# A change to a kernel

A Trainium2 kernel in raw Bass. Each change is traced through the code before it is run; then its result is given, and at the end why.

## The inputs

From the reference program:

~~~python
kernel_name = 'mk_decoder_postln_d1_seqx_r8_0eec67'
~~~

The reference program's inputs, by name, type and shape:

~~~text
x: float32 [1, 1024, 128]
ctx_1024: float32 [1, 6404, 128]
mask_Bx1xSxS2_fk0: float32 [1, 1, 1024, 6404]
L0_attn_wq: float32 [128, 128]
L0_attn_bq: float32 [128]
L0_attn_wk: float32 [128, 128]
L0_attn_bk: float32 [128]
L0_attn_wv: float32 [128, 128]
L0_attn_bv: float32 [128]
L0_attn_wo: float32 [128, 128]
L0_attn_bo: float32 [128]
L0_xattn_Wq: float32 [128, 128]
L0_xattn_bq: float32 [128]
L0_xattn_Wk: float32 [128, 128]
L0_xattn_bk: float32 [128]
L0_xattn_Wv: float32 [128, 128]
L0_xattn_bv: float32 [128]
L0_xattn_Wo: float32 [128, 128]
L0_xattn_bo: float32 [128]
L0_ffn_Wg: float32 [128, 8]
L0_ffn_W1: float32 [8, 128, 176]
L0_ffn_W2: float32 [8, 128, 176]
L0_ffn_W3: float32 [8, 176, 128]
L0_ffn_Ws1: float32 [128, 352]
L0_ffn_Ws2: float32 [128, 352]
L0_ffn_Ws3: float32 [352, 128]
~~~

## The kernel

This version passes the check below. Parts that the changes do not touch are left out, as marked.

~~~python
from contextlib import ExitStack
import numpy as np
import concourse.bass as bass
from concourse import mybir
F32 = mybir.dt.float32
BF16 = mybir.dt.bfloat16
I32 = mybir.dt.int32
ALU = mybir.AluOpType
ACT = mybir.ActivationFunctionType
AX = mybir.AxisListType
P = 128
BANK = 512
T = 1024
D = 128
H = 16
HD = D // H
PAIRS = H // 2
QT = T // P
HALVES = T // BANK
LC = 6404
NC_ = -(-LC // P)
LP = NC_ * P
CH = [(c, min(BANK, LP - c)) for c in range(0, LP, BANK)]
E, HE, HS = 8, 176, 352
HID = E * HE + HS
FCH = [(c, min(P, HID - c)) for c in range(0, HID, P)]
FORDER = [j for j, (c, _) in enumerate(FCH) if c >= E * HE] + [j for j, (c, _) in enumerate(FCH) if c < E * HE]
NEXP = sum(c < E * HE for c, _ in FCH)
SCALE = float(1.0 / np.sqrt(np.float32(HD)))
MASKED = -1.0e9
EPS = 1e-5
SPREAD = 60.0
VW = HD + 1
QPART = (0, 1, 2, 0, 1, 0)
KPART = (0, 0, 0, 1, 1, 2)
NTERM = len(QPART)
STACK = 64
SHIFT_ROW = NTERM * HD
MASK_ROW = SHIFT_ROW + 1
RING = 6
class Plan:
    def __init__(self, name, tiles, slots, causal):
        self.name, self.tiles, self.slots, self.causal = name, tiles, slots, causal
        self.width = tiles * P
        self.lag = slots - 1
        self.steps = [(a, kt) for a in range(2) for kt in range(tiles)]
        self.n = len(self.steps)
        self.ring = RING if self.n % RING == 0 else 4
        assert self.n % slots == 0 and self.n % self.ring == 0
        self.groups = [(a, list(range(k, min(k + 2, tiles)))) for a in range(2) for k in range(0, tiles, 2)]
        self.per_head = len(self.groups) // 2
    def group_of(self, s):
        a, kt = self.steps[s]
        return a * self.per_head + kt // 2
    def last_step(self, g):
        a, kts = self.groups[g]
        return a * self.tiles + kts[-1]
    def first_query(self, kt, half):
        return max(half * BANK, kt * P if self.causal else 0)
    def halves(self, kt):
        return [x for x in range(HALVES) if self.first_query(kt, x) < (x + 1) * BANK]
SELF = Plan("self", T // P, 2, True)
CROSS = Plan("cross", NC_, 3, False)
def build(nc, A, out):
    ctx = ExitStack()
    with ctx:
        def sb(name, shape, dt=F32):
            return ctx.enter_context(nc.sbuf_tensor(name, shape, dt))
        def dram(name, shape, dt):
            return nc.dram_tensor(name, shape, dt)
        sems = {}
        def sem(name):
            if name not in sems:
                sems[name] = ctx.enter_context(nc.semaphore(name))
            return sems[name]
        class Chain:
            def __init__(self, eng, name):
                self.eng, self.sem, self.n = eng, sem(name), 0
            def link(self, ins):
                self.n += 1
                ins.then_inc(self.sem, 1)
                self.eng.wait_ge(self.sem, self.n)
        ps = ctx.enter_context(nc.psum_tensor("ps", [P, 8, BANK], F32))
        flat = ps[:, :, :].rearrange("p b n -> p (b n)")
        region_k = sb("region_k", [P, LP])
        region_m = sb("region_m", [P, LP])
        ctxT = region_k
        kT_cross = region_m
        kst = {"cross": region_k[:, :].bitcast(BF16), "self": sb("kst_self", [P, 2 * T], BF16)[:, :]}
        qs = sb("qs", [P, H, T], BF16)
        ring = sb("ring", [P, RING, T])
# ... lines 92 to 94 left out
        PIECE = LP // PAIRS
# ... lines 96 to 135 left out
        MW = -(-LC // 8)
        MPIECES = [(c, min(MW, LC - c)) for c in range(0, LC, MW)]
        MCOLS = len(MPIECES)
        mchk = [kst["self"].bitcast(F32), yn[:, :, :].rearrange("p t c -> p (t c)")]
        row0 = region_m[:, 0:LC]
        qscr = {n: dram("qscr_" + n, [H, 3, HD, T], BF16) for n in ("self", "cross")}
        kscr = {"self": dram("kscr_self", [H, 3, HD, T], BF16), "cross": dram("kscr_cross", [H, 3, HD, LP], BF16)}
        sscr = {n: dram("sscr_" + n, [H, T], BF16) for n in ("self", "cross")}
        mscr = dram("mscr", [3, LP], BF16)
        oscr = {n: dram("oscr_" + n, [2, H, VW, T], F32) for n in ("self", "cross")}
        wscr = dram("wscr", [E, T], F32)
        kTscr = dram("kTscr", [P, LP], F32)
        block = ctx.enter_context(nc.Block())
        g = lambda pair, per, off: pair * per + off
# ... lines 150 to 155 left out
                slot = s % pl.slots
                if not (first and s < pl.slots):
                    pe.wait_ge(exped, g(p, pl.n, s - pl.slots + 1))
                if s == 0:
                    pe.wait_ge(k_loaded, g(p, 16 * NTERM, 16 * NTERM))
                keys = kst[n][:, bass.ds((p % 2) * pl.width + kt * P, P)]
                for x in pl.halves(kt):
                    q0 = pl.first_query(kt, x)
                    queries = lambda lo, hi: qs[:, bass.ds(2 * p + a, 1), lo:hi].rearrange("p h n -> p (h n)")
                    at = 2 * slot * BANK
                    if pl.causal and q0 == kt * P:
                        pe.matmul(flat[:, at + q0:at + q0 + P], identb[:, :], trib[:, :], start=True, stop=False)
                        last = pe.matmul(flat[:, at + q0:at + q0 + P], keys, queries(q0, q0 + P), start=False, stop=True)
                        q0 += P
                    if q0 < (x + 1) * BANK:
                        last = pe.matmul(flat[:, at + q0:at + (x + 1) * BANK], keys, queries(q0, (x + 1) * BANK),
                                         start=True, stop=True)
                last.then_inc(scored, 1)
            def values(p, first, gi):
                a, kts = pl.groups[gi]
                pe.wait_ge(exped, g(p, pl.n, pl.last_step(gi) + 1))
                if gi % pl.per_head == 0:
                    pe.wait_ge(vh_ready, g(p, 2, a + 1))
                    if not (first and a == 0):
                        pe.wait_ge(evicted, g(p, 4, 2 * a))
                for kt in kts:
                    for x in pl.halves(kt):
                        q0 = pl.first_query(kt, x)
                        row = 32 * (2 * (kt % 2) + x)
                        last = pe.matmul(ps[row:row + VW, 6 + x, q0 - x * BANK:BANK], vh[a][:, kt, :],
                                         ring[:, (a * pl.tiles + kt) % pl.ring, q0:(x + 1) * BANK],
                                         start=kt < 2, stop=pl.causal or kt + 2 >= pl.tiles, skip_group_check=True)
                last.then_inc(valued, 1)
            def pair(p, first):
                for s in range(pl.n):
                    scores(p, first, s)
                    for gi in range(len(pl.groups)):
                        at = pl.last_step(gi) + pl.lag
                        if at == s:
                            values(p, first, gi)
                        elif at == s + pl.n and not first:
                            values(p - 1, False, gi)
            pair(0, True)
            with pe.Fori(1, PAIRS) as p:
                pair(p, False)
            for gi in range(len(pl.groups)):
                if pl.last_step(gi) + pl.lag >= pl.n:
                    values(PAIRS - 1, False, gi)
        def exponentials(act, pl):
            n = pl.name
            scored, exped, valued = sem(n + "_scored"), sem(n + "_exped"), sem(n + "_valued")
            def pair(p, first):
                for s in range(pl.n):
                    a, kt = pl.steps[s]
                    slot, q0 = s % pl.slots, pl.first_query(kt, pl.halves(kt)[0])
                    before = s - pl.ring
                    if before >= 0:
                        act.wait_ge(valued, g(p, len(pl.groups), pl.group_of(before) + 1))
                    elif not first:
                        act.wait_ge(valued, g(p - 1, len(pl.groups), pl.group_of(before + pl.n) + 1))
                    act.wait_ge(scored, g(p, pl.n, s + 1))
                    act.activation(ring[:, s % pl.ring, q0:], flat[:, 2 * slot * BANK + q0:2 * (slot + 1) * BANK],
                                   ACT.Exp).then_inc(exped, 1)
            pair(0, True)
            with act.Fori(1, PAIRS) as p:
                pair(p, False)
        def evict(dve, pl, p, first, a):
            n = pl.name
            dve.wait_ge(sem(n + "_valued"), g(p, len(pl.groups), (a + 1) * pl.per_head))
            if not first:
                dve.wait_ge(sem(f"{n}_stored{a}"), g(p, 64, 0))
            for x in range(HALVES):
                dve.tensor_copy(oev[a][:, x, :], ps[:, 6 + x, :]).then_inc(sem(n + "_evicted"), 1)
        def head_values(pool, pl, then):
            n = pl.name
            def pair(p, first):
                for a in range(2):
                    if not first:
                        pool.wait_ge(sem(n + "_valued"), g(p - 1, len(pl.groups), (a + 1) * pl.per_head))
                    pool.tensor_copy(vh[a][:, 0:pl.tiles, :],
                                     vx[n][:, bass.ds(2 * p + a, 1), :, :].rearrange("p h t c -> p (h t) c"))\
                        .then_inc(sem(n + "_vh_ready"), 1)
                then(p, first)
            pair(0, True)
            with pool.Fori(1, PAIRS) as p:
                pair(p, False)
        def load_keys(sp, pl, p):
            n = pl.name
            for a in range(2):
                row = STACK * a
                for part in range(3):
                    terms = [i for i in range(NTERM) if KPART[i] == part]
                    src = kscr[n][bass.ds(2 * p + a, 1), part]
                    src = bass.AP(src.tensor, src.offset, [[0, len(terms)], [pl.width, HD], [1, pl.width]])
                    sp.dma_start(kst[n][row:row + HD * len(terms), bass.ds((p % 2) * pl.width, pl.width)], src)\
                        .then_inc(sem(n + "_k_loaded"), 16)
                    row += HD * len(terms)
        def store_heads(sp, pl):
            n = pl.name
            def pair(p, first, last):
                if not last:
                    if not first:
                        sp.wait_ge(sem(n + "_scored"), g(p, pl.n, 0))
                    sp.wait_ge(sem(n + "_k_loaded"), g(p, 16 * NTERM, 16 * NTERM))
                    load_keys(sp, pl, p + 1)
                for a in range(2):
                    sp.wait_ge(sem(n + "_evicted"), g(p, 4, 2 * a + 2))
                    for part in range(2):
                        for x in range(HALVES):
                            row = 32 * (2 * part + x)
                            sp.dma_start(oscr[n][part, bass.ds(2 * p + a, 1), :, x * BANK:(x + 1) * BANK]
                                         .rearrange("h c n -> (h c) n"), oev[a][row:row + VW, x, :])\
                                .then_inc(sem(f"{n}_stored{a}"), 16)
            pair(0, True, False)
            with sp.Fori(1, PAIRS - 1) as p:
                pair(p, False, False)
            pair(PAIRS - 1, False, True)
            for a in range(2):
                sp.wait_ge(sem(f"{n}_stored{a}"), g(PAIRS, 64, 0))
            for part in range(2):
                skip = P if pl.causal and part else 0
                for i, (row, step) in enumerate(((0, T), (HD, 0))):
                    src = bass.AP(oscr[n], (part * H * VW + row) * T + skip, [[VW * T, H], [step, HD], [1, T - skip]])
                    sp.dma_start(ring[:, 2 * i + part, skip:], src).then_inc(sem(n + "_gathered"), 16)
        def split(dve, ch, src, parts, tmp):
            ch.link(dve.tensor_copy(parts[0], src))
            ch.link(dve.tensor_tensor(tmp, src, parts[0], ALU.subtract))
            ch.link(dve.tensor_copy(parts[1], tmp))
            return dve.tensor_tensor(parts[2], tmp, parts[1], ALU.subtract)
        def queries_pe(pe, n, wq):
            for x in range(HALVES):
                last = pe.matmul(ps[:, x, :], wq[:, :], xT[:, x * BANK:(x + 1) * BANK], start=True, stop=True)
            last.then_inc(sem(n + "_q_projected"), 1)
        def bounds_pe(pe, n):
            for i in range(2):
                pe.wait_ge(sem(n + "_bound_terms"), i + 1)
                for x in range(HALVES):
                    last = pe.matmul(ps[0:H, 2 * i + x, :], hblk[:, :], ring[:, 2 * i, x * BANK:(x + 1) * BANK],
                                     start=True, stop=True)
                last.then_inc(sem(n + "_bounds"), 1)
        def queries_dve(dve, ch, n, bq):
            dve.wait_ge(sem(n + "_q_projected"), 1)
            ch.link(dve.tensor_scalar(qT[n][:, :], flat[:, 0:T], bq[:, :], SCALE, ALU.add, ALU.mult))
            split(dve, ch, qT[n][:, :], [qp[:, i, :] for i in range(3)], ring[:, 1, :]).then_inc(sem(n + "_q_split"), 1)
        def bounds_dve(dve, ch, n):
            q, kmax, kmin = qT[n][:, :], ext[n][:, 0:1], ext[n][:, 1:2]
            ch.link(dve.tensor_scalar(ring[:, 0, :], q, 0.0, kmax, ALU.max, ALU.mult))
            ch.link(dve.tensor_scalar(ring[:, 3, :], q, 0.0, kmin, ALU.min, ALU.mult))
            ch.link(dve.tensor_tensor(ring[:, 0, :], ring[:, 0, :], ring[:, 3, :], ALU.add))
            ch.link(dve.tensor_scalar(ring[:, 2, :], q, 0.0, kmin, ALU.max, ALU.mult))
            ch.link(dve.tensor_scalar(ring[:, 3, :], q, 0.0, kmax, ALU.min, ALU.mult))
            ch.link(dve.tensor_tensor(ring[:, 2, :], ring[:, 2, :], ring[:, 3, :], ALU.add))
            dve.tensor_tensor(ring[:, 2, :], ring[:, 0, :], ring[:, 2, :], ALU.subtract).then_inc(sem(n + "_bound_terms"), 2)
            dve.wait_ge(sem(n + "_bounds"), 1)
            dve.tensor_scalar(shift[:, :], flat[0:H, 0:T], -1.0, None, ALU.mult).then_inc(sem(n + "_shift"), 1)
            dve.wait_ge(sem(n + "_bounds"), 2)
            ch.link(dve.tensor_scalar(inr[:, :], flat[0:H, 2 * BANK:2 * BANK + T], SPREAD, None, ALU.is_le))
            dve.tensor_reduce(good[0:H, GOOD[n]:GOOD[n] + 1], inr[:, :], AX.X, ALU.add).then_inc(sem(n + "_ranged"), 1)
        def queries_sp(sp, n):
            sp.wait_ge(sem(n + "_q_split"), 1)
            for part in range(3):
                src = bass.AP(qscr[n], part * HD * T, [[3 * HD * T, H], [T, HD], [1, T]])
                sp.dma_start(src, qp[:, part, :]).then_inc(sem(n + "_q_stored"), 16)
            sp.wait_ge(sem(n + "_q_stored"), 48)
            if n == "self":
                sp.wait_ge(sem("stacks_cleared"), 3)
            for a in range(2):
                row, t = STACK * a, 0
                while t < NTERM:
                    m = 1
                    while t + m < NTERM and QPART[t + m] == QPART[t + m - 1] + 1:
                        m += 1
                    src = qscr[n][a:H:2, 0:m].rearrange("h r d n -> h (r d) n").rearrange("h r n -> r h n")
                    sp.dma_start(qs[row:row + m * HD, a:H:2, :], src).then_inc(sem(n + "_q_loaded"), 16)
                    row, t = row + m * HD, t + m
            sp.wait_ge(sem(n + "_shift"), 1)
            sp.dma_start(sscr[n][:, :], shift[:, :]).then_inc(sem(n + "_shift_stored"), 16)
            sp.wait_ge(sem(n + "_shift_stored"), 16)
            for a in range(2):
                row = STACK * a + SHIFT_ROW
                sp.dma_start(qs[row:row + 1, a:H:2, :], bass.AP(sscr[n], a * T, [[0, 1], [2 * T, PAIRS], [1, T]]))\
                    .then_inc(sem(n + "_q_loaded"), 16)
        QLOADS = 2 * 3 + 2
        LOADED = 4
        GOOD = {"self": 0, "cross": 1, "mask_sign": 2, "mask_rows": 4}
        HOLD = 2 * H * T + T * LC + LP
        def normalise_heads(dve, ch, n):
            dve.wait_ge(sem(n + "_gathered"), 64)
            ch.link(dve.tensor_tensor(ring[:, 2, :], ring[:, 2, :], ring[:, 3, :], ALU.add))
            ch.link(dve.reciprocal(ring[:, 2, :], ring[:, 2, :]))
            ch.link(dve.tensor_tensor(ring[:, 0, :], ring[:, 0, :], ring[:, 1, :], ALU.add))
            dve.tensor_tensor(ring[:, 0, :], ring[:, 0, :], ring[:, 2, :], ALU.mult).then_inc(sem(n + "_heads"), 1)
        def project_out(pe, n, wo, heads):
            pe.wait_ge(sem(n + "_heads"), 1)
            for t in range(QT):
                last = pe.matmul(ps[:, t // 4, t % 4 * P:(t % 4 + 1) * P], heads[:, t * P:(t + 1) * P], wo[:, :],
                                 start=True, stop=True)
            last.then_inc(sem(n + "_y"), 1)
        def norm_dve(dve, ch, n, dst):
            dve.wait_ge(sem(n + "_y"), 1)
            ch.link(dve.tensor_tensor(yn[:, :, :].rearrange("p t c -> p (t c)"), flat[:, 0:T],
                                      xn[:, :, :].rearrange("p t c -> p (t c)"), ALU.add))
            for t in range(QT):
                last = dve.bn_stats(st[:, t, :], yn[:, t, :])
            ch.link(last)
            for t in range(QT):
                last = dve.bn_aggr(mv[:, t, :], st[:, t, :])
            ch.link(last)
            dve.tensor_scalar(rstd[:, :], mv[:, :, 1], EPS, None, ALU.add).then_inc(sem(n + "_var"), 1)
            dve.wait_ge(sem(n + "_std"), 1)
            ch.link(dve.reciprocal(rstd[:, :], rstd[:, :]))
            for t in range(QT):
                dve.tensor_scalar(dst[:, t, :], yn[:, t, :], mv[:, t, 0:1], rstd[:, t:t + 1], ALU.subtract, ALU.mult)\
                    .then_inc(sem(n + "_normed"), 1)
        def norm_act(act, n):
            act.wait_ge(sem(n + "_var"), 1)
            act.activation(rstd[:, :], rstd[:, :], ACT.Sqrt).then_inc(sem(n + "_std"), 1)
        def turn_pe(pe, n, src):
            for t in range(QT):
                pe.wait_ge(sem(n + "_normed"), t + 1)
                last = pe.transpose(ps[:, 2 + t // 4, t % 4 * P:(t % 4 + 1) * P], src[:, t, :], ident[:, :])
            last.then_inc(sem(n + "_turned"), 1)
        def turn_dve(dve, n):
            dve.wait_ge(sem(n + "_turned"), 1)
            dve.tensor_copy(xT[:, :], flat[:, 2 * BANK:2 * BANK + T]).then_inc(sem(n + "_xT"), 1)
        srow = qs[:, :, :].rearrange("p h n -> p (h n)").bitcast(F32)
        mrow = [ring[:, :, :].rearrange("p s n -> p (s n)"), oev[0][:, :, :].rearrange("p x n -> p (x n)")]
        MR = RING * T
        heads_g = oev[1][:, :, :].rearrange("p x n -> p (x n)")
        probT = xT[:, :].rearrange("p (b n) -> p b n", b=2)
        qhead, orow = w["q1"], w["k1"]
        keys_of = {"gself": T, "gcross": LC}
        def key_chunks(n):
            return [(c, min(BANK, keys_of[n] - c)) for c in range(0, keys_of[n], BANK)]
        def key_groups(pl):
            return [list(range(k, min(k + 4, pl.tiles))) for k in range(0, pl.tiles, 4)]
        def general_pe(pe, n, pl, kT, q):
            chunks, groups = key_chunks(n), key_groups(pl)
            with pe.Fori(0, QT) as qt:
                with pe.Fori(0, H) as h:
                    it = qt * H + h
                    pe.wait_ge(sem(n + "_qhead"), it + 1)
                    for c, (k0, m) in enumerate(chunks):
                        if c >= 4:
                            pe.wait_ge(sem(n + "_masked"), it * len(chunks) + c - 3)
                        pe.matmul(ps[:, c % 4, 0:m], qhead[:, :], kT[:, k0:k0 + m], start=True, stop=True)\
                            .then_inc(sem(n + "_scored"), 1)
                    pe.wait_ge(sem(n + "_exped"), it + 1)
                    def turn(i):
                        if i >= 2:
                            pe.wait_ge(sem(n + "_probT"), it * len(groups) + i - 1)
                        for j, kt in enumerate(groups[i]):
                            last = pe.transpose(ps[:, 4 + i % 2, j * P:(j + 1) * P], srow[:, kt * P:(kt + 1) * P], ident[:, :])
                        last.then_inc(sem(n + "_turned_p"), 1)
                    turn(0)
                    for i, kts in enumerate(groups):
                        if i + 1 < len(groups):
                            turn(i + 1)
                        pe.wait_ge(sem(n + "_probT"), it * len(groups) + i + 1)
                        for j, kt in enumerate(kts):
                            last = pe.matmul(ps[:, 6, 0:HD], probT[:, i % 2, j * P:(j + 1) * P],
                                             vx[pl.name][:, bass.ds(h, 1), kt, 0:HD].rearrange("p h d -> p (h d)"),
                                             start=kt == 0, stop=kt == pl.tiles - 1)
                        last.then_inc(sem(n + "_summed"), 1)
                pe.wait_ge(sem(n + "_headed"), (qt + 1) * H)
                pe.transpose(ps[:, 7, 0:P], orow[:, :], ident[:, :]).then_inc(sem(n + "_turned_o"), 1)
        def general_act(act, n, pl):
            groups = key_groups(pl)
            with act.Fori(0, QT) as qt:
                with act.Fori(0, H) as h:
                    it = qt * H + h
                    act.wait_ge(sem(n + "_maxed"), it + 1)
                    act.activation(srow[:, 0:keys_of[n]], srow[:, 0:keys_of[n]], ACT.Exp, bias=stat[:, 1:2],
                                   accum_out=stat[:, 2:3]).then_inc(sem(n + "_exped"), 1)
                    for i, kts in enumerate(groups):
                        act.wait_ge(sem(n + "_turned_p"), it * len(groups) + i + 1)
                        if i >= 2:
                            act.wait_ge(sem(n + "_summed"), it * len(groups) + i - 1)
                        act.activation(probT[:, i % 2, 0:len(kts) * P], ps[:, 4 + i % 2, 0:len(kts) * P], ACT.Copy)\
                            .then_inc(sem(n + "_probT"), 1)
        def general_dve(dve, n, pl, q, factor):
            chunks, groups = key_chunks(n), key_groups(pl)
            with dve.Fori(0, QT) as qt:
                with dve.Fori(0, H) as h:
                    it = qt * H + h
                    dve.tensor_scalar(qhead[:, :], q[:, bass.ds(qt * P, P)], hblk[:, bass.ds(h, 1)], None, ALU.mult)\
                        .then_inc(sem(n + "_qhead"), 1)
                    dve.wait_ge(sem(n + "_mask_in"), (qt + 1) * 32)
                    for c, (k0, m) in enumerate(chunks):
                        mask = mrow[0][:, k0:k0 + m] if k0 < MR else mrow[1][:, k0 - MR:k0 - MR + m]
                        dve.wait_ge(sem(n + "_scored"), it * len(chunks) + c + 1)
                        dve.scalar_tensor_tensor(out=srow[:, k0:k0 + m], in0=mask, scalar=factor, in1=ps[:, c % 4, 0:m],
                                                 op0=ALU.mult, op1=ALU.add).then_inc(sem(n + "_masked"), 1)
                    dve.wait_ge(sem(n + "_masked"), (it + 1) * len(chunks))
                    dve.tensor_reduce(stat[:, 0:1], srow[:, 0:keys_of[n]], AX.X, ALU.max).then_inc(sem(n + "_max"), 1)
                    dve.wait_ge(sem(n + "_max"), it + 1)
                    dve.tensor_scalar(stat[:, 1:2], stat[:, 0:1], -1.0, None, ALU.mult).then_inc(sem(n + "_maxed"), 1)
                    dve.wait_ge(sem(n + "_exped"), it + 1)
                    dve.reciprocal(stat[:, 3:4], stat[:, 2:3]).then_inc(sem(n + "_inverse"), 1)
                    dve.wait_ge(sem(n + "_inverse"), it + 1)
                    dve.wait_ge(sem(n + "_summed"), (it + 1) * len(groups))
                    dve.tensor_scalar(orow[:, bass.ds(h * HD, HD)], ps[:, 6, 0:HD], stat[:, 3:4], None, ALU.mult)\
                        .then_inc(sem(n + "_headed"), 1)
                dve.wait_ge(sem(n + "_turned_o"), qt + 1)
                dve.tensor_copy(heads_g[:, bass.ds(qt * P, P)], ps[:, 7, 0:P]).then_inc(sem(n + "_heads_copied"), 1)
            dve.wait_ge(sem(n + "_heads_copied"), QT)
        def general_sp(sp, n, mask):
            wide = keys_of[n]
            cut = MR if wide > MR else wide // 2
            def load(qt):
                rows = mask[bass.ds(qt * P, P), :]
                second = mrow[1][:, 0:wide - cut] if wide > MR else mrow[0][:, cut:wide]
                sp.dma_start(mrow[0][:, 0:cut], rows[:, 0:cut]).then_inc(sem(n + "_mask_in"), 16)
                sp.dma_start(second, rows[:, cut:wide]).then_inc(sem(n + "_mask_in"), 16)
            load(0)
            with sp.Fori(1, QT) as qt:
                sp.wait_ge(sem(n + "_masked"), qt * H * len(key_chunks(n)))
                load(qt)
        def fast_failed(eng):
            eng.wait_ge(sem("flagged"), 1)
            return eng.value_load(flag[0:1, 0:1], min_val=0, max_val=1) != 0
        w1 = region_m[:, 0:HID]
        w2 = region_m[:, HID:2 * HID]
        w3 = region_m[:, 2 * HID:2 * HID + len(FCH) * D].rearrange("p (j c) -> p j c", c=D)
        wbc = [qs[:, :, :].rearrange("p h n -> p (h n)").bitcast(F32)[:, i * T:(i + 1) * T] for i in range(8)] + \
            [region_k[:, i * T:(i + 1) * T] for i in range(3)]
        WSEGS = sum((c + m - 1) // HE - c // HE + 1 for c, m in FCH[:NEXP])
        UNITS = [(j, x) for j in FORDER for x in range(HALVES)]
        def queries_sp_self(sp):
            sp.wait_ge(sem("self_k_split"), 1)
            for part in range(3):
                sp.dma_start(bass.AP(kscr["self"], part * HD * T, [[3 * HD * T, H], [T, HD], [1, T]]), kp_self[:, part, :])\
                    .then_inc(sem("self_k_stored"), 16)
            sp.wait_ge(sem("self_k_stored"), 48)
            sp.wait_ge(sem("stacks_cleared"), 3)
            for a in range(2):
                for b in range(2):
                    row = STACK * a + SHIFT_ROW
                    sp.dma_start(kst["self"][row:row + 1, b * T:(b + 1) * T], A["c_ones"][:, 0:T]).then_inc(sem("kfix_self"), 16)
            load_keys(sp, SELF, 0)
            queries_sp(sp, "self")
        def hbuf(i):
            return ring[:, i % 4, 0:BANK]
        @block.sync
        def _(sp):
            ld = lambda dst, src, s: sp.dma_start(dst, src).then_inc(sem(s), 16)
            ld(xT[:, :], A["xT"], "ld_xT")
            for n in ("q1", "k1", "v1"):
                ld(w[n][:, :], A["w_" + n], "ld_" + n)
            for n in ("q1", "k1"):
                ld(bcol[n][:, :], A["b_" + n], "ld_bcol")
            ld(brow["v1"][:, :], bass.AP(A["b_v1"].tensor, 0, [[0, P], [1, D]]), "ld_brow1")
            for i, n in enumerate(("hblk", "trib", "identb", "ident")):
                ld({"hblk": hblk, "trib": trib, "identb": identb, "ident": ident}[n][:, :], A["c_" + n], "ld_const")
            for n in ("k2", "v2"):
                ld(w[n][:, :], A["w_" + n], "ld_kv2")
            ld(bcol["k2"][:, :], A["b_k2"], "ld_kv2")
            ld(brow["v2"][:, :], bass.AP(A["b_v2"].tensor, 0, [[0, P], [1, D]]), "ld_kv2")
            queries_sp_self(sp)
            store_heads(sp, SELF)
            sp.wait_ge(sem("mask_split"), 1)
            for i in range(3):
                sp.dma_start(mscr[i, :].rearrange("(p j) -> p j", p=P), mkp[:, i, :]).then_inc(sem("mask_stored"), 16)
            sp.wait_ge(sem("k_stored"), 8 * 48)
            sp.wait_ge(sem("cross_cleared"), 1)
            sp.wait_ge(sem("mask_stored"), 48)
            for b in range(2):
                for a in range(2):
                    row = STACK * a + SHIFT_ROW
                    sp.dma_start(kst["cross"][row:row + 1, b * LP:(b + 1) * LP], A["c_ones"]).then_inc(sem("kfix_cross"), 16)
                    sp.dma_start(kst["cross"][row + 1:row + 4, b * LP:(b + 1) * LP], mscr[:, :]).then_inc(sem("kfix_cross"), 16)
            load_keys(sp, CROSS, 0)
            queries_sp(sp, "cross")
            store_heads(sp, CROSS)
            with sp.If(fast_failed(sp)):
                sp.dma_start(region_k[:, :], kTscr[:, :]).then_inc(sem("general_in"), 16)
                sp.dma_start(xn[:, :, :], A["x"][0].rearrange("(t p) c -> p t c", p=P)).then_inc(sem("general_in"), 16)
                general_sp(sp, "gself", A["c_causal"])
                sp.wait_ge(sem("gself_masked"), QT * H * len(key_chunks("gself")))
                general_sp(sp, "gcross", A["mask"])
            with sp.Else():
                sp.nop()
            sp.wait_ge(sem("wT_ready"), 1)
            sp.dma_start(wscr[:, :], wT[:, :]).then_inc(sem("w_stored"), 16)
            sp.wait_ge(sem("w_stored"), 16)
            for j, (c, m) in enumerate(FCH[:NEXP]):
                r = 0
                while r < m:
                    e = (c + r) // HE
                    k = min(m - r, (e + 1) * HE - c - r)
                    sp.dma_start(wbc[j][r:r + k, :], bass.AP(wscr, e * T, [[0, k], [1, T]])).then_inc(sem("w_spread"), 16)
                    r += k
            sp.wait_ge(sem("ffn_normed"), QT)
            sp.dma_start(out[0].rearrange("(t p) c -> p t c", p=P), yn[:, :, :]).then_inc(sem("stored"), 16)
            sp.wait_ge(sem("stored"), 16)
        @block.gpsimd
        def _(pool):
            ld = lambda dst, src, s: pool.dma_start(dst, src).then_inc(sem(s), 16)
            for i in range(0, len(CH), LOADED):
                c, m = CH[i][0], sum(m for _, m in CH[i:i + LOADED])
                ld(ctxT[:, c:c + m], A["ctxT"][:, c:c + m], f"ld_ctx{i // LOADED}")
            ld(mk[:, :], A["mask"][0, :].rearrange("(p j) -> p j", p=P), "ld_mk")
            ld(xn[:, :, :], A["x"][0].rearrange("(t p) c -> p t c", p=P), "ld_x")
            for n in ("o1", "q2", "o2"):
                ld(w[n][:, :], A["w_" + n], "ld_late")
            ld(bcol["q2"][:, :], A["b_q2"], "ld_late")
            for n in ("o1", "o2"):
                ld(brow[n][:, :], bass.AP(A["b_" + n].tensor, 0, [[0, P], [1, D]]), "ld_late")
            ld(wg[:, :], A["wg"], "ld_late")
            ld(tri8[:, :, :], bass.AP(A["c_tri8"].tensor, 0, [[0, P], [E, E], [1, E]]), "ld_late")
            pool.memset(kst["self"], 0.0).then_inc(sem("stacks_cleared"), 1)
            pool.memset(qs[:, :, :], 0.0).then_inc(sem("q_zeroed"), 1)
            pool.wait_ge(sem("q_zeroed"), 1)
            for a in range(2):
                r = STACK * a + 32
                pool.memset(qs[r:r + 32, a:H:2, :], 1.0).then_inc(sem("stacks_cleared"), 1)
                pool.wait_ge(sem("stacks_cleared"), a + 2)
            for i, n in enumerate(("self", "cross")):
                pool.memset(vx[n][:, :, :, HD:VW], 1.0).then_inc(sem("v_ones"), 1)
                pool.wait_ge(sem("v_ones"), i + 1)
            pool.wait_ge(sem("self_v_ready"), 1)
            pool.wait_ge(sem("k_evicted"), len(CH))
            pool.dma_start(kTscr[:, :], kT_cross[:, :]).then_inc(sem("kT_saved"), 16)
            def store_key_piece(p, first):
                pool.wait_ge(sem("k_split"), g(p, 1, 1))
                for part in range(3):
                    pool.dma_start(bass.AP(kscr["cross"], p * PIECE + part * HD * LP, [[3 * HD * LP, H], [LP, HD], [1, PIECE]]),
                                   kp[:, part, :]).then_inc(sem("k_stored"), 16)
            head_values(pool, SELF, store_key_piece)
            pool.wait_ge(sem("ctx_projected"), len(CH) * 2)
            pool.memset(region_k[:, :], 0.0).then_inc(sem("cross_cleared"), 1)
            pool.wait_ge(sem("k_stored"), PAIRS * 48)
            pool.wait_ge(sem("extrema"), 2 * PAIRS)
            pool.wait_ge(sem("kT_saved"), 16)
            ld(row0, bass.AP(A["mask"].tensor, 0, [[0, P], [1, LC]]), "ld_row0")
            pool.wait_ge(sem("cross_v_ready"), len(CH))
            pool.wait_ge(sem("self_valued"), g(PAIRS, len(SELF.groups), 0))
            def load_mask_rows(p, first):
                for j, (c, m) in enumerate(MPIECES):
                    if j >= 2 or not first:
                        pool.wait_ge(sem("checked"), g(p, MCOLS, j - 1))
                    pool.dma_start(mchk[j % 2][:, 0:m], A["mask"][bass.ds(p * P, P), c:c + m])\
                        .then_inc(sem(f"ld_mask{j % 2}"), 16)
            pool.wait_ge(sem("self_normed"), QT)
            head_values(pool, CROSS, load_mask_rows)
            pool.wait_ge(sem("checked"), MCOLS * PAIRS)
            for dst, src in ((w1, "w1"), (w2, "w2"), (w3, "w3")):
                ld(dst, A[src], "ld_ffn")
        @block.tensor
        def _(pe):
            pe.wait_ge(sem("ld_xT"), 16)
            pe.wait_ge(sem("ld_q1"), 16)
            queries_pe(pe, "self", w["q1"])
            pe.wait_ge(sem("ld_k1"), 16)
            for x in range(HALVES):
                last = pe.matmul(ps[:, 2 + x, :], w["k1"][:, :], xT[:, x * BANK:(x + 1) * BANK], start=True, stop=True)
            last.then_inc(sem("self_k_projected"), 1)
            pe.wait_ge(sem("ld_v1"), 16)
            for t in range(QT):
                last = pe.matmul(ps[:, 4 + t // 4, t % 4 * P:(t % 4 + 1) * P], xT[:, t * P:(t + 1) * P], w["v1"][:, :],
                                 start=True, stop=True)
            last.then_inc(sem("self_v_projected"), 1)
            pe.wait_ge(sem("ld_kv2"), 64)
            pe.wait_ge(sem("self_v_ready"), 1)
            for i, (c, m) in enumerate(CH):
                if i == 1:
                    pe.wait_ge(sem("ld_const"), 64)
                    bounds_pe(pe, "self")
                pe.wait_ge(sem(f"ld_ctx{i // LOADED}"), 16)
                if i:
                    pe.wait_ge(sem("k_evicted"), i)
                pe.matmul(ps[:, 4, 0:m], w["k2"][:, :], ctxT[:, c:c + m], start=True, stop=True).then_inc(sem("ctx_projected"), 1)
                if i:
                    pe.wait_ge(sem("cross_v_ready"), i)
                for t in range(m // P):
                    last = pe.matmul(ps[:, 5, t * P:(t + 1) * P], ctxT[:, c + t * P:c + (t + 1) * P], w["v2"][:, :],
                                     start=True, stop=True)
                last.then_inc(sem("ctx_projected"), 1)
            pe.wait_ge(sem("sums_cleared"), 1)
            pe.wait_ge(sem("self_q_loaded"), 16 * QLOADS)
            pe.wait_ge(sem("kfix_self"), 64)
            pe.wait_ge(sem("self_ranged"), 1)
            scores_and_values(pe, SELF)
            pe.wait_ge(sem("ld_late"), 16 * 8)
            project_out(pe, "self", w["o1"], ring[:, 0, :])
            turn_pe(pe, "self", xn)
            pe.wait_ge(sem("self_xT"), 1)
            queries_pe(pe, "cross", w["q2"])
            bounds_pe(pe, "cross")
            pe.wait_ge(sem("cross_q_loaded"), 16 * QLOADS)
            pe.wait_ge(sem("kfix_cross"), 128)
            pe.wait_ge(sem("cross_ranged"), 1)
            scores_and_values(pe, CROSS)
            pe.wait_ge(sem("goods_summed"), 2)
            pe.matmul(ps[0:1, 0, 0:2], ones[:, :], goods[:, :], start=True, stop=True).then_inc(sem("goods_counted"), 1)
            with pe.If(fast_failed(pe)):
                general_pe(pe, "gself", SELF, kT_self[:, :], qT["self"])
                project_out(pe, "gself", w["o1"], heads_g)
                turn_pe(pe, "gself", xn)
                pe.wait_ge(sem("gself_xT"), 1)
                queries_pe(pe, "gcross", w["q2"])
                general_pe(pe, "gcross", CROSS, region_k[:, :], qT["cross"])
                pe.wait_ge(sem("general_done"), 1)
            with pe.Else():
                pe.nop()
            project_out(pe, "cross", w["o2"], ring[:, 0, :])
            turn_pe(pe, "cross", xn)
            pe.wait_ge(sem("cross_xT"), 1)
            for t in range(QT):
                last = pe.matmul(ps[:, 4, t * E:(t + 1) * E], xT[:, t * P:(t + 1) * P], wg[:, :], start=True, stop=True)
            last.then_inc(sem("routed"), 1)
            pe.wait_ge(sem("ld_ffn"), 48)
            def hidden(i):
                j, x = UNITS[i]
                c, m = FCH[j]
                if i >= 3:
                    pe.wait_ge(sem("gated"), i - 2)
                if i == 2:
                    pe.wait_ge(sem("wT_ready"), 1)
                for k, wk in enumerate((w1, w2)):
                    last = pe.matmul(ps[0:m, 2 * (i % 3) + k, :], wk[:, c:c + m], xT[:, x * BANK:(x + 1) * BANK],
                                     start=True, stop=True)
                last.then_inc(sem("hidden"), 1)
            def down(i):
                j, x = UNITS[i]
                c, m = FCH[j]
                if j >= NEXP:
                    pe.wait_ge(sem("gated"), i + 1)
                else:
                    pe.wait_ge(sem("activated"), i + 1 - 2 * (len(FCH) - NEXP))
                pe.matmul(ps[:, 6 + x, :], w3[0:m, j, :], hbuf(i)[0:m, :], start=j == FORDER[0],
                          stop=j == FORDER[-1]).then_inc(sem("down"), 1)
            hidden(0)
            hidden(1)
            pe.wait_ge(sem("sel_ready"), 1)
            for t in range(QT):
                last = pe.transpose(ps[0:E, 4 + t // 4, t % 4 * P:(t % 4 + 1) * P], sel[:, t, :], ident[:, :])
            last.then_inc(sem("wT_turned"), 1)
            for i in range(2, len(UNITS) + 2):
                if i < len(UNITS):
                    hidden(i)
                down(i - 2)
            pe.wait_ge(sem("yT_copied"), 1)
            for t in range(QT):
                last = pe.transpose(ps[:, t // 4, t % 4 * P:(t % 4 + 1) * P], ring[:, 5, t * P:(t + 1) * P], ident[:, :])
            last.then_inc(sem("ffn_y"), 1)
        @block.scalar
        def _(act):
            exponentials(act, SELF)
            norm_act(act, "self")
            exponentials(act, CROSS)
            with act.If(fast_failed(act)):
                general_act(act, "gself", SELF)
                norm_act(act, "gself")
                general_act(act, "gcross", CROSS)
            with act.Else():
                act.nop()
            norm_act(act, "cross")
            act.wait_ge(sem("logits_shifted"), 1)
            act.activation(lg[:, :, :], lg[:, :, :], ACT.Exp).then_inc(sem("logits_exped"), 1)
            for i, (j, x) in enumerate(UNITS):
# ... lines 717 to 723 left out
        def _(dve):
# ... lines 725 to 757 left out
            W = LP // 8
            dve.wait_ge(sem("k_evicted"), len(CH))
            for p in range(PAIRS):
# ... lines 761 to 770 left out
                dve.tensor_tensor(parts[2], tmp, parts[1], ALU.subtract).then_inc(sem("k_split"), 1)
                n = min(W, LC - c)
                dve.tensor_reduce(extc[:, 0, p:p + 1], kT_cross[:, c:c + n], AX.X, ALU.max).then_inc(sem("extrema"), 1)
                dve.tensor_reduce(extc[:, 1, p:p + 1], kT_cross[:, c:c + n], AX.X, ALU.min).then_inc(sem("extrema"), 1)
# ... lines 775 to 800 left out
            def check_mask(p, j):
                c, m = MPIECES[j]
                piece = mchk[j % 2][:, 0:m]
                dve.wait_ge(sem(f"ld_mask{j % 2}"), g(p, 8 * MCOLS, 16 * (j // 2 + 1)))
                dve.tensor_tensor(piece, piece, row0[:, c:c + m], ALU.is_equal).then_inc(sem("compared"), 1)
                dve.wait_ge(sem("compared"), g(p, MCOLS, j + 1))
                dve.tensor_reduce(good[:, bass.ds(p * MCOLS + GOOD["mask_rows"] + j, 1)], piece, AX.X, ALU.add)\
                    .then_inc(sem("checked"), 1)
            def cross_pair(p, first):
                for a in range(2):
                    for j in range(a * MCOLS // 2, (a + 1) * MCOLS // 2):
                        check_mask(p, j)
                    evict(dve, CROSS, p, first, a)
# ... lines 814 to 818 left out
            dve.wait_ge(sem("goods_counted"), 1)
            ch.link(dve.tensor_scalar(held[:, 0:1], ps[0:1, 0, 0:1], float(HOLD), None, ALU.not_equal))
            ch.link(dve.tensor_scalar(held[:, 1:2], ps[0:1, 0, 1:2], 0.5, None, ALU.is_lt))
            dve.tensor_tensor(flag[:, :], held[:, 0:1], held[:, 1:2], ALU.max).then_inc(sem("flagged"), 1)
            normalise_heads(dve, ch, "cross")
            with dve.If(fast_failed(dve)):
                gch = Chain(dve, "dve_general_chain")
                dve.wait_ge(sem("general_in"), 32)
                dve.wait_ge(sem("cross_heads"), 1)
# ... lines 828 to 838 left out
                gch.link(last)
                gch.link(dve.memset(srow[:, LC:LP], 0.0))
                general_dve(dve, "gcross", CROSS, qT["cross"], MASKED)
                dve.tensor_copy(ring[:, 0, :], heads_g).then_inc(sem("general_done"), 1)
# ... lines 843 to 883 left out
def kernel(**inputs):
# ... lines 885 to 891 left out
    f = _np.float32
    ctx = _np.zeros((LP, D), f)
    ctx[:LC] = i["ctx_1024"][0]
    mask = _np.ones((T, LP), f)
    mask[:, :LC] = i["mask_Bx1xSxS2_fk0"][0, 0]
    cat = lambda a, s: _np.concatenate([_np.transpose(i[a], (1, 0, 2)).reshape(D, E * HE), i[s]], 1)
    w3 = _np.zeros((len(FCH) * P, D), f)
    w3[:HID] = _np.concatenate([i["L0_ffn_W3"].reshape(E * HE, D), i["L0_ffn_Ws3"]], 0)
    arrays = {
# ... lines 901 to 908 left out
        "w3": w3.reshape(len(FCH), P, D).transpose(1, 0, 2),
        "c_ones": _np.ones((1, LP), bf), "c_ident": _np.eye(P, dtype=f), "c_identb": _np.eye(P).astype(bf),
        "c_trib": _np.where(_np.arange(P)[None, :] < _np.arange(P)[:, None], -1e30, 0.0).astype(bf),
        "c_hblk": (_np.arange(P)[:, None] // HD == _np.arange(H)[None, :]).astype(f),
# ... lines 913 to 917 left out
    for name, a in arrays.items():
        a = _np.ascontiguousarray(a)
        sent[f"in_{name}"] = a
        args[name] = nc.dram_tensor(f"in_{name}", a.shape, _mybir.dt.from_np(a.dtype), kind="ExternalInput").ap()
    out = nc.dram_tensor("out_0", (1, T, D), _mybir.dt.float32, kind="ExternalOutput").ap()
# ... lines 923 to 927 left out
~~~

## The check

Each version is built for the chip and then run in the instruction-level simulator with its race detector on. The run must end, and the outputs must be finite and agree with the reference within bounds. A version can fail by a data race, a semaphore race, a deadlock, NaN or inf, wrong values, a read of memory that it has not written, or a refusal by the build. The simulator fills memory that was never written with NaN and refuses most reads of bytes that still belong to an earlier tile. The race detector takes semaphore waits and drains, with what follows from them, as order. Queue order serves between TensorE's matmuls and transposes, except in the row-tile case below; on another engine it does not order a compute instruction's write after an earlier compute instruction's read, whatever the distance. It also counts as data races, when nothing orders them, two engines on one PSUM bank and 32-partition quadrant, reads included; two matmuls from different row tiles of one tiling mode into one bank and quadrant; and two Pool instructions in which different Q7 cores both read or both write the same 16 partitions, the cores being counted from each operand's start partition. A wait on an engine's compute instruction covers its earlier compute instructions. Most reads of SBUF or PSUM bytes last written under another tensor's name are refused, padding included.

## Change 1, to the kernel above

~~~diff
--- before.py
+++ after.py
@@ -338,7 +338,7 @@
         QLOADS = 2 * 3 + 2
         LOADED = 4
         GOOD = {"self": 0, "cross": 1, "mask_sign": 2, "mask_rows": 4}
-        HOLD = 2 * H * T + T * LC + LP
+        HOLD = 7 + 2 * H * T + T * LC + LP
         def normalise_heads(dve, ch, n):
             dve.wait_ge(sem(n + "_gathered"), 64)
             ch.link(dve.tensor_tensor(ring[:, 2, :], ring[:, 2, :], ring[:, 3, :], ALU.add))
@@ -528,6 +528,7 @@
             queries_sp(sp, "cross")
             store_heads(sp, CROSS)
             with sp.If(fast_failed(sp)):
+                sp.wait_ge(sem("cross_heads"), 1)
                 sp.dma_start(region_k[:, :], kTscr[:, :]).then_inc(sem("general_in"), 16)
                 sp.dma_start(xn[:, :, :], A["x"][0].rearrange("(t p) c -> p t c", p=P)).then_inc(sem("general_in"), 16)
                 general_sp(sp, "gself", A["c_causal"])
~~~

### Trace

1. Hunk 1: `HOLD` gains 7. It is compared once, by DVE, in `held[:, 0:1] = (ps[0:1,0,0:1] != HOLD)`, which feeds `flag`. Hunk 2: SP, inside `If(fast_failed(sp))`, gains `wait_ge(cross_heads, 1)` before the loads into `region_k`, `xn` and the mask rows in `ring`.

2. HOLD: 2·16·1024 = 32768, T·LC = 1024·6404 = 6557696, LP = 51·128 = 6528, sum 6596992. The new value 6596999 is below 2^24, so it is exact in fp32. The passing count tops out at 6596992, so `not_equal` gives 1 and `flag` is 1. SP, PE, ACT and DVE all read the same flag and all take the general branch.

3. Can the new wait hang? The increment is the last instruction of `normalise_heads(dve, ch, "cross")`, before the DVE `If`. It needs `cross_gathered` 64, from four DMAs at the end of `store_heads(sp, CROSS)`, issued before SP's `If`. No cycle; the semaphore reaches 1 and is incremented once.

4. What does the wait protect? `general_sp` writes `mrow[0]`, which is `ring`. `normalise_heads` reads and writes slots 0 to 3. The wait orders load(0) behind its last instruction and the earlier ones. `mrow[1]` is `oev[0]`; its store DMAs were met by the `cross_stored` waits. ACT's and PE's cross uses of `ring` precede `goods_counted`, hence `flagged`.

5. `region_k` overwrite: PE's cross scores come before the goods matmul, and the flag chain covers them. `kTscr` was written by Pool, which waits `kT_saved` before its cross `head_values`, so that store reaches SP through PE and the flag. `xn`: the self transposes on PE are earlier still. DVE waits `general_in` 32, the sum of both DMAs, so no partial count passes.

6. gself masks: wide 1024, cut 512, two DMAs, 32 per row tile. qt=0 needs 32; qt=1 loads after `gself_masked` 32; qt=7 after 224. The switch to gcross waits 8·16·2 = 256. For gcross, cut is 6144 and 260 columns go to `oev[0]`; 13 chunks, so qt=1 waits 208. Each reload follows all mask reads.

7. PSUM per head: chunk 4 reuses bank 0 after `masked` it·13+1. Does chunk 0 of the next head meet a DVE read? PE needs `qhead` it+2 by then, a DVE instruction behind all masked reads. Banks 4/5: `turn(i)` waits `probT` i−1, meaning group i−2 was copied. Bank 6: DVE's read precedes the next `qhead`. Bank 7: `heads_copied` precedes the next tile's `qhead`.

8. SBUF per head: `qhead` is rewritten after `summed`, which covers PE's score reads. `srow` is rewritten after the same wait. `probT` half i%2 is rewritten after `summed` i−1. `stat[:,0:1]` and `stat[:,3:4]` are rewritten only after DVE waits for the next head's `masked`, which covers the earlier reads. `orow` waits for `turned_o`. The Trainium skill's PSUM page lets ScalarE and VectorE read banks, and each scalar_tensor_tensor takes only one PSUM tensor input, as that page demands.

9. `probT` aliases `xT`. In gcross, ACT writes it after `turned_p`, behind PE's query matmuls that read `xT`. The gself write of `xT` comes after all gself sums. No overlap.

10. Padding: gcross exponentiates 0:6404; PE transposes up to 6528. `dve.memset(srow[:, LC:LP], 0.0)` is linked ahead of `general_dve`, so columns 6404 to 6527 are written and contribute zero.

11. Tail: `heads_g` is copied to `ring[:, 0, :]` with `general_done`, after mask DMAs and reads have ended. PE waits for it, then runs `project_out("cross")`. The stale `cross_heads` value does no harm there. SP's `wbc` writes into `qs` and `region_k` wait on `wT_ready`, behind this.

12. Pool has no branch; its FFN loads go to `region_m`, which no printed general line touches. DVE lines 828 to 838 (self general call, bias, norm, cross queries) and the places of `kT_self` and `vx` are left out and stay unjudged.

13. Forecast: the general path now runs and computes the same attention by exact row maxima. The riskiest new access is SP's mask DMA into `ring`, closed by `sp.wait_ge(sem("cross_heads"), 1)`. No printed line leads to a failure; the unseen DVE lines are the remaining risk.

Verdict before the run: it passes the check (chance of passing: 77 in 100).

### Result

The version passed the check.

## Why change 1 passed

A near version failed with a data race:

~~~text
RaceCondition: Single-core race (core 0)
WRITE(ring) without proper synchronization with prior op WRITE(ring) that updates cross_gathered to 16, but this WRITE only waited on cross_gathered >= 0. Both are SDMA packets (numbered per (queue, engine) ring, over the whole run, in the order their producers registered them): prior is packets on HWDGE queue of SP (qSPDynamicHW) engines 0,1,2,3,4,5,6,7,8,9,10,11,12,13,14,15 (#285 on engine 0); current is packets on HWDGE queue of SP (qSPDynamicHW) engines 0,1,2,3,4,5,6,7,8,9,10,11,12,13,14,15 (#291 on engine 0): the two DMAs spray these bytes over their engines differently (or the simulator  [cut]
[cut]
~~~

From that version to this one:

~~~diff
--- before.py
+++ after.py
@@ -529,4 +529,5 @@
             store_heads(sp, CROSS)
             with sp.If(fast_failed(sp)):
+                sp.wait_ge(sem("cross_heads"), 1)
                 sp.dma_start(region_k[:, :], kTscr[:, :]).then_inc(sem("general_in"), 16)
                 sp.dma_start(xn[:, :, :], A["x"][0].rearrange("(t p) c -> p t c", p=P)).then_inc(sem("general_in"), 16)
~~~

`HOLD` becomes 6596999 against a passing count of 6596992, so `not_equal` sets the flag and the fallback runs. Its first mask DMA writes `mrow[0][:, 0:cut]`, which is `ring`. Just before, `store_heads(sp, CROSS)` issues four DMAs into `ring` slots 0 to 3 that increment `cross_gathered`, and SP itself never waits for them.

The added `sp.wait_ge(sem("cross_heads"), 1)` closes this. `cross_heads` is raised by the last instruction of `normalise_heads`, which begins with `dve.wait_ge(sem(n + "_gathered"), 64)`. All four gathers have therefore landed, and DVE's reads and writes of slots 0 to 3 are over, before SP loads a mask.

The near version lacks only that line. Its message names two SP writes of `ring`, the prior one raising `cross_gathered` to 16 and the current one having waited for 0. The current one is likely the first mask load: #285 plus four gathers and two `general_in` loads gives #291, if each takes one number.

The deciding rule is on the Trainium skill's DMA page: a shared queue does not order two DMAs, and only the full completion count shows that data has landed. The message agrees. In the kernel before the change, `flag` is 0 when the count matches and the second test, `is_lt` 0.5 on `ps[0:1, 0, 1:2]`, gives 0 too; this branch is then skipped.

On a chip. No chip run of this version is shown, and a pass in the simulator leaves that open.

The trace in hindsight. The forecast was right. Steps 3 and 4 decided it: step 3 ties `cross_heads` to `cross_gathered` 64, and step 4 places the mask load into `ring` behind `normalise_heads`. Together they cover the pair in the message, though step 4 speaks of DVE's accesses and does not name the gather DMAs as the competing write. The recounts hold: 6596992, 6144 and 260 columns, 13 chunks, waits of 32, 224, 256 and 208. The result settles step 12's doubt for the simulator: the left-out DVE lines and the places of `kT_self` and `vx` hold on the fallback path. Step 13's claim that the fallback computes the same attention rested partly on those unseen lines.

To carry over. When a change makes a dormant fallback branch run, check each buffer that its first DMAs overwrite against DMAs issued just before on the same queue, and find the wait, direct or through another engine, that covers their full completion count.
